# Attention block: split float32r weighting for the low key tiles of the upper query half, with the rotary work moved to its own buffers and rebalanced across VectorE, GpSimd and ScalarE

A Trainium2 kernel in raw Bass, reviewed for correctness before it was run.

## The reference

~~~python
import numpy as np
import jax
import jax.numpy as jnp
def _softmax(x, axis=-1):
    return jax.nn.softmax(x, axis=axis)
def _gelu(x):
    return jax.nn.gelu(x, approximate=True)
def _silu(x):
    return jax.nn.silu(x)
def _sigmoid(x):
    return jax.nn.sigmoid(x)
def _layernorm(x, axis=-1, eps=1e-05):
    m = jnp.mean(x, axis=axis, keepdims=True)
    v = jnp.var(x, axis=axis, keepdims=True)
    return (x - m) / jnp.sqrt(v + eps)
def _scatter_add(tgt, idx, src, axis=0):
    return tgt.at[idx].add(src)
def _segment_sum(src, seg, n):
    return jax.ops.segment_sum(src, seg, n)
kernel_name = 'mk_seq_postln_d1_jaxref_r8_8416f4'
def setup_inputs(seed: int=0):
    np.random.seed(seed)
    _w = jnp.asarray
    def _L0_attn_setup():
        import jax, jax.numpy as jnp
        import numpy as np
        INFTY_APPROX = 1e+30
        ROTARY_BASE = 10000.0
        D_HEAD = 128
        def rope(x, base=ROTARY_BASE):
            *_, length, width = x.shape
            half = width // 2
            positions = jnp.arange(length)[:, None].astype(jnp.float32)
            ang_freqs = jnp.power(base, -jnp.arange(half) / half)[None, :]
            radians = positions * ang_freqs
            cos = jnp.cos(radians).astype(x.dtype)[None, None]
            sin = jnp.sin(radians).astype(x.dtype)[None, None]
            even, odd = jnp.split(x, 2, axis=-1)
            return jnp.concatenate([even * cos - odd * sin, even * sin + odd * cos], axis=-1)
        key = jax.random.key(seed)
        ks = jax.random.split(key, 5)
        B, T, M, H, D = (2, 256, 128, 8, D_HEAD)
        x = jax.random.normal(ks[0], (B, T, M), dtype=jnp.float32)
        scale = M ** (-0.5)
        wq = jax.random.normal(ks[1], (M, H, D), dtype=jnp.float32) * scale
        wk = jax.random.normal(ks[2], (M, H, D), dtype=jnp.float32) * scale
        wv = jax.random.normal(ks[3], (M, H, D), dtype=jnp.float32) * scale
        wo = jax.random.normal(ks[4], (H, D, M), dtype=jnp.float32) * scale
        return {'x': x, 'wq': wq, 'wk': wk, 'wv': wv, 'wo': wo}
    _L0_attn_in = _L0_attn_setup()
    def _L0_ffn_setup():
        import jax, jax.numpy as jnp
        import numpy as np
        EPS = 1e-12
        def rms_norm(t, gamma):
            n = jnp.maximum(jnp.linalg.norm(t, axis=-1, keepdims=True), EPS)
            scale = jnp.sqrt(jnp.asarray(t.shape[-1], t.dtype))
            return t / n * scale * gamma
        key = jax.random.key(seed)
        ks = jax.random.split(key, 4)
        b, s, d = (4, 512, 128)
        e, t = (8, 64)
        hidden = 4 * d
        return {'x': jax.random.normal(ks[0], (b, s, d), dtype=jnp.float32), 'gamma_x': jnp.ones((d,), dtype=jnp.float32), 'gamma_slot': jnp.ones((d,), dtype=jnp.float32), 'slot_embeds': jax.random.normal(ks[1], (e, t, d), dtype=jnp.float32), 'w1': jax.random.normal(ks[2], (d, hidden), dtype=jnp.float32) * (1.0 / np.sqrt(d)), 'w2': jax.random.normal(ks[3], (hidden, d), dtype=jnp.float32) * (1.0 / np.sqrt(hidden))}
    _L0_ffn_in = _L0_ffn_setup()
    _d = {'L0_attn_x': _L0_attn_in['x'], 'L0_attn_wq': _L0_attn_in['wq'], 'L0_attn_wk': _L0_attn_in['wk'], 'L0_attn_wv': _L0_attn_in['wv'], 'L0_attn_wo': _L0_attn_in['wo'], 'L0_ffn_gamma_x': _L0_ffn_in['gamma_x'], 'L0_ffn_gamma_slot': _L0_ffn_in['gamma_slot'], 'L0_ffn_slot_embeds': _L0_ffn_in['slot_embeds'], 'L0_ffn_w1': _L0_ffn_in['w1'], 'L0_ffn_w2': _L0_ffn_in['w2']}
    _x0 = _d['L0_attn_x']
    _d['L0_attn_x'] = jax.random.normal(jax.random.fold_in(jax.random.key(seed), 1), (8, 1024, 128), dtype=_x0.dtype)
    del _x0
    return _d
def reference(L0_attn_x, L0_attn_wq, L0_attn_wk, L0_attn_wv, L0_attn_wo, L0_ffn_gamma_x, L0_ffn_gamma_slot, L0_ffn_slot_embeds, L0_ffn_w1, L0_ffn_w2):
    def _L0_attn_ref(x, wq, wk, wv, wo):
        import jax, jax.numpy as jnp
        import numpy as np
        INFTY_APPROX = 1e+30
        ROTARY_BASE = 10000.0
        D_HEAD = 128
        def rope(x, base=ROTARY_BASE):
            *_, length, width = x.shape
            half = width // 2
            positions = jnp.arange(length)[:, None].astype(jnp.float32)
            ang_freqs = jnp.power(base, -jnp.arange(half) / half)[None, :]
            radians = positions * ang_freqs
            cos = jnp.cos(radians).astype(x.dtype)[None, None]
            sin = jnp.sin(radians).astype(x.dtype)[None, None]
            even, odd = jnp.split(x, 2, axis=-1)
            return jnp.concatenate([even * cos - odd * sin, even * sin + odd * cos], axis=-1)
        B, T, M = x.shape
        q = jnp.einsum('bim,mhd->bhid', x, wq)
        k = jnp.einsum('bim,mhd->bhid', x, wk)
        v = jnp.einsum('bim,mhd->bhid', x, wv)
        q = rope(q)
        k = rope(k)
        s = jnp.einsum('bhid,bhjd->bhij', q, k) / jnp.asarray(D_HEAD, q.dtype)
        i = jnp.arange(T)[:, None]
        j = jnp.arange(T)[None, :]
        mask = (i < j)[None, None]
        s = s - jnp.asarray(INFTY_APPROX, s.dtype) * mask
        p = jax.nn.softmax(s, axis=-1)
        o = jnp.einsum('bhij,bhjd->bhid', p, v)
        return jnp.einsum('bhid,hdm->bim', o, wo)
    def _L0_ffn_ref(x, gamma_x, gamma_slot, slot_embeds, w1, w2):
        import jax, jax.numpy as jnp
        import numpy as np
        EPS = 1e-12
        def rms_norm(t, gamma):
            n = jnp.maximum(jnp.linalg.norm(t, axis=-1, keepdims=True), EPS)
            scale = jnp.sqrt(jnp.asarray(t.shape[-1], t.dtype))
            return t / n * scale * gamma
        b, s, d = x.shape
        e, t, _ = slot_embeds.shape
        xn = rms_norm(x, gamma_x)
        se = rms_norm(slot_embeds, gamma_slot)
        logits = jnp.einsum('bsd,etd->bset', xn, se)
        dispatch = jax.nn.softmax(logits, axis=1)
        slots = jnp.einsum('bsd,bset->betd', xn, dispatch)
        h = jax.nn.gelu(slots @ w1, approximate=False)
        processed = h @ w2
        combine = jax.nn.softmax(logits.reshape(b, s, e * t), axis=-1)
        out = jnp.einsum('bnd,bsn->bsd', processed.reshape(b, e * t, d), combine)
        return out
    x = L0_attn_x
    x = _layernorm(x + _L0_attn_ref(x, L0_attn_wq, L0_attn_wk, L0_attn_wv, L0_attn_wo), axis=-1)
    x = _layernorm(x + _L0_ffn_ref(x, L0_ffn_gamma_x, L0_ffn_gamma_slot, L0_ffn_slot_embeds, L0_ffn_w1, L0_ffn_w2), axis=-1)
    return x
_drawn_inputs = setup_inputs
def setup_inputs(seed=0):
    import zlib
    import numpy as np
    out = dict(_drawn_inputs(seed))
    spreads = {'L0_ffn_gamma_x': (1.0, 0.2), 'L0_ffn_gamma_slot': (1.0, 0.2)}
    factors = {}
    for name, (base, spread) in spreads.items():
        noise = np.random.default_rng([zlib.crc32(name.encode()), seed]).standard_normal(out[name].shape)
        drawn = base * np.exp(spread * noise) if base else spread * noise
        out[name] = jnp.asarray(drawn.astype(out[name].dtype))
    for name, factor in factors.items():
        out[name] = (out[name] * factor).astype(out[name].dtype)
    return out
~~~

## The kernel before

This version passed the check below.

Parts that the change does not touch are left out, as marked.

~~~python
from contextlib import ExitStack
import numpy as np
import concourse.bass as bass
from concourse import mybir
P = 128
BANK = 512
ALU = mybir.AluOpType
ACT = mybir.ActivationFunctionType
AX = mybir.AxisListType
F32 = mybir.dt.float32
F32R = mybir.dt.float32r
BF16 = mybir.dt.bfloat16
ROTARY_BASE = 10000.0
MASKED = -1e30
LN_EPS = 1e-5
WQ_HI, WQ_LO, WK_HI, WK_LO = range(4)
class Scope:
    def __init__(self, nc, ctx):
        self.nc, self.ctx = nc, ctx
    def sb(self, name, shape, dt):
        return self.ctx.enter_context(self.nc.sbuf_tensor(name, shape, dt))
    def ps(self, name, shape):
        return self.ctx.enter_context(self.nc.psum_tensor(name, shape, F32))
    def sem(self, name):
        return self.ctx.enter_context(self.nc.semaphore(name))
def matmul_split(pe, out, stat_hi, stat_lo, mov_hi, mov_lo, start, stop):
    pe.matmul(out, stat_hi, mov_hi, start=start, stop=False, skip_group_check=True)
    pe.matmul(out, stat_hi, mov_lo, start=False, stop=False, skip_group_check=True)
    return pe.matmul(out, stat_lo, mov_hi, start=False, stop=stop, skip_group_check=True)
def wait_apart(eng, sem, value, ticks):
    eng.wait_ge(sem, value)
    eng.sem_inc(ticks, 1)
# ... lines 33 to 41 left out
def prepare_block(nc, x, wq, wk, wv, wo, kept):
    B, T, M = x.shape
    H = wq.shape[1]
    NT = T // P
    with ExitStack() as ctx:
# ... lines 47 to 71 left out
        def _(act):
# ... lines 73 to 75 left out
            act.wait_ge(x_turned, 1)
            act.activation(kept.x_whole[:, :], ps_x[:, :], ACT.Copy).then_inc(x_copied, 1)
            act.wait_ge(x_copied, 1)
            act.activation(kept.x_t[:, 0, :], kept.x_whole[:, :], ACT.Copy).then_inc(x_hi, 1)
            act.wait_ge(wv_turned, 1)
            act.activation(wv_t[:, :, :], ps_w[:, 0, :].rearrange("p (h m) -> p h m", h=H),
                           ACT.Copy).then_inc(wv_copied, 1)
            act.wait_ge(wvo_made, 1)
            act.activation(kept.wvo[:, :, :], ps_w[:, 1, :].rearrange("p (h m) -> p h m", h=H),
                           ACT.Copy).then_inc(wvo_copied, 1)
        @block.vector
        def _(dve):
            for i, (hi, lo, scale) in enumerate(((WQ_HI, WQ_LO, 1.0 / P), (WK_HI, WK_LO, 1.0))):
                dve.wait_ge(w_landed[i], 16)
                raw = w_raw[:, i, :].rearrange("p (h d) -> p h d", h=H)
                dve.tensor_scalar(kept.w[:, :, hi, :], raw, scale, None, ALU.mult).then_inc(qk_split, 1)
                dve.wait_ge(qk_split, 2 * i + 1)
                dve.scalar_tensor_tensor(kept.w[:, :, lo, :], raw, scale, f32(kept.w[:, :, hi, :]),
                                         ALU.mult, ALU.subtract).then_inc(qk_split, 1)
                if i == 0:
                    dve.wait_ge(x_hi, 1)
                    dve.tensor_tensor(kept.x_t[:, 1, :], kept.x_whole[:, :], f32(kept.x_t[:, 0, :]),
                                      ALU.subtract).then_inc(x_lo, 1)
        @block.tensor
        def _(pe):
# ... lines 101 to 120 left out
    return np.concatenate([cos, cos]), np.concatenate([-sin, sin])
SLOT_TILES = ((7,), (6,), (5,), (4,), (3, 2), (1, 0))
TILES = (7, 6, 5, 4, 3, 2, 1, 0)
TURN_BANKS = tuple(
    [(s, [(t, 0, 4)]) if half == 0 else (s, [(t, 4, t + 1)])
     for s, t in enumerate((7, 6, 5, 4)) for half in range(2)]
    + [(4, [(3, 0, 4)]), (4, [(2, 0, 3)]), (5, [(1, 0, 2), (0, 0, 1)])])
NB_TURN = len(TURN_BANKS)
BANKS_HIGH = 8
FILLS = 9
F_V0 = 3
F_S7, F_S6, F_Q, F_K, F_S5, F_S4, F_V, F_S32, F_S10, F_S7_NEXT, F_S6_NEXT = range(4, 15)
SCORE_FILLS = (F_S7, F_S6, F_S5, F_S4, F_S32, F_S10)
def attention_block(nc, x, kept, rope_c, rope_s, y_t, B, H, T):
    NT = T // P
    D = P
    assert NT == 8 and H % 2 == 0
    width = {t: P * (t + 1) for t in TILES}
    p_at, at = {}, 0
# ... lines 140 to 143 left out
    K_ALL, Q_FIRST, Q_REST = range(3)
    PARTS = ((1, slice(0, T)), (0, slice(6 * P, T)), (0, slice(0, 6 * P)))
    with ExitStack() as ctx:
        s = Scope(nc, ctx)
        rope = s.sb("rope", [P, 2, T], F32)
        w_in = [s.sb(f"w_in{i}", [P, 4, D], F32R) for i in range(2)]
        wvo_in = [s.sb(f"wvo_in{i}", [P, D], F32) for i in range(2)]
        x_in = [s.sb(f"x_in{i}", [P, 2, T], F32R) for i in range(2)]
        xw_in = [s.sb(f"xw_in{i}", [P, T], F32) for i in range(2)]
        qk = [[s.sb(f"{n}{i}", [P, 2, T], F32R) for n in "qk"] for i in range(2)]
        v_in = [s.sb(f"v{i}", [P, T], F32) for i in range(2)]
        unrot = [s.sb(f"unrot_{n}", [P, T], F32) for n in "qk"]
        swapped = [s.sb(f"swapped_{n}", [P, T], F32) for n in "qk"]
        probs = s.sb("probs", [P, at], F32)
        pt = [s.sb("pt_low", [P, 4, BANK], F32), s.sb("pt_high", [P, 8, BANK], F32)]
        y_out = s.sb("y_out", [P, T], F32)
        neg_max = s.sb("neg_max", [P, 2, NT], F32)
        sums = s.sb("sums", [P, 2, NT], F32)
        inv = s.sb("inv", [P, 2, NT], F32)
        ident = s.sb("ident1", [P, P], F32)
        ident_b = s.sb("ident_b", [P, P], BF16)
        mask_b = s.sb("mask_b", [P, P], BF16)
        zeros_b = s.sb("zeros_b", [P, BANK], BF16)
        ps_slot = s.ps("ps_slot", [P, 2, T])
        ps_turn = s.ps("ps_turn", [P, 2, BANK])
# ... lines 169 to 172 left out
        rope_landed = s.sem("rope_landed")
        w_landed = [s.sem(f"w_landed{i}") for i in range(2)]
        x_landed = [s.sem(f"x_landed_a{i}") for i in range(2)]
        filled = s.sem("filled")
        turned = s.sem("turned")
        pv_done = s.sem("pv_done")
        maxed = s.sem("maxed")
        inverted = s.sem("inverted")
        v_copied = s.sem("v_copied")
        q_mul, k_cos = s.sem("q_mul"), s.sem("k_cos")
        k_sin = s.sem("k_sin")
        rotated = [s.sem(f"rotated_{n}") for n in ("k", "q_first", "q_rest")]
        hi_made = [s.sem(f"hi_made_{n}") for n in ("k", "q_first", "q_rest")]
        lo_made = [s.sem(f"lo_made_{n}") for n in ("k", "q_first", "q_rest")]
        exped = s.sem("exped")
        qk_raw, turn_copied = s.sem("qk_raw"), s.sem("turn_copied")
        y_copied, y_free = s.sem("y_copied"), s.sem("y_free")
        normed = s.sem("normed")
        swap_landed = [s.sem(f"swap_landed_{n}") for n in "qk"]
        def slot(fill, par):
            return ps_slot[:, (fill + par * FILLS - 1) % 2, :]
        def turn_views(bank_no, par):
            at = 0
            bank = (bank_no + par * NB_TURN) % 2
            for t, j0, j1 in TURN_BANKS[bank_no][1]:
                c = (t % 4) * P
                src = ps_turn[:, bank, at:at + (j1 - j0) * P].rearrange("p (j c) -> p j c", c=P)
                yield pt[t // 4][:, j0:j1, c:c + P], src
                at += (j1 - j0) * P
        block = ctx.enter_context(nc.Block())
        @block.sync
        def _(sp):
            def load_w(head, par):
                sp.dma_start(f32(w_in[par][:, :, :]), f32(kept.w[:, head, :, :])).then_inc(w_landed[par], 16)
                sp.dma_start(wvo_in[par][:, :], kept.wvo[:, head, :]).then_inc(w_landed[par], 16)
            def load_x(par):
                sp.dma_start(f32(x_in[par][:, :, :]), f32(kept.x_t[:, :, :])).then_inc(x_landed[par], 16)
                sp.dma_start(xw_in[par][:, :], kept.x_whole[:, :]).then_inc(x_landed[par], 16)
            def load_x_rows(batch):
                sp.dma_start(kept.x_rows[:, :, :], x[batch, :, :].rearrange("(t p) m -> p t m", p=P))\
                  .then_inc(x_rows_landed, 16)
            def swap(which, raw_count):
                sp.wait_ge(qk_raw, raw_count)
                for half in range(2):
                    sp.dma_start(swapped[which][64 * half:64 * half + 64, :],
                                 unrot[which][64 - 64 * half:128 - 64 * half, :]).then_inc(swap_landed[which], 16)
            load_w(0, 0)
            load_x(0)
            sp.dma_start(rope[:, 0, :], rope_c).then_inc(rope_landed, 16)
            sp.dma_start(rope[:, 1, :], rope_s).then_inc(rope_landed, 16)
            swap(0, 1)
            swap(1, 2)
# ... lines 225 to 259 left out
        def _(pool):
            pool.memset(ident[:, :], 0.0).then_inc(consts, 1)
            pool.memset(ident_b[:, :], 0.0).then_inc(consts, 1)
            pool.memset(mask_b[:, :], 0.0).then_inc(consts, 1)
            pool.memset(zeros_b[:, :], 0.0).then_inc(consts, 1)
            pool.memset(y_out[:, :], 0.0).then_inc(y_free, 1)
            pool.wait_ge(consts, 4)
            for m in (ident, ident_b):
                pool.affine_select(out=m[:, :], in_=m[:, :], compare_op=ALU.not_equal, fill=1.0,
                                   base=0, pattern=[[-1, P]], channel_multiplier=1).then_inc(consts, 1)
            pool.affine_select(out=mask_b[:, :], in_=mask_b[:, :], compare_op=ALU.is_ge, fill=MASKED,
                               base=0, pattern=[[-1, P]], channel_multiplier=1).then_inc(consts, 1)
            def mul_sin_k(count):
                wait_apart(pool, swap_landed[1], count * 32, ticks)
                pool.tensor_tensor(swapped[1][:, :], swapped[1][:, :], rope[:, 1, :], ALU.mult).then_inc(k_sin, 1)
            def norm(head_no, par, slot_no):
                wait_apart(pool, inverted, head_no * 6 + slot_no + 1, ticks)
                for t in SLOT_TILES[slot_no]:
                    tile = probs[:, p_at[t]:p_at[t] + width[t]]
                    pool.tensor_scalar(tile, tile, inv[:, par, stat_col[t]:stat_col[t] + 1], 1.0,
                                       ALU.mult, ALU.mult).then_inc(normed, 1)
            pool.wait_ge(rope_landed, 32)
            mul_sin_k(1)
            norm(0, 0, 0)
            norm(0, 0, 1)
            def head(head_no, par):
                norm(head_no, par, 2)
                norm(head_no, par, 3)
                mul_sin_k(head_no + 2)
                norm(head_no, par, 4)
                norm(head_no, par, 5)
                norm(head_no + 1, 1 - par, 0)
                norm(head_no + 1, 1 - par, 1)
            with pool.Fori(0, B) as b:
                wait_apart(pool, x_hi, b + 1, ticks)
                pool.tensor_tensor(kept.x_t[:, 1, :], kept.x_whole[:, :], f32(kept.x_t[:, 0, :]),
                                   ALU.subtract).then_inc(x_lo, 1)
                with pool.Fori(0, H // 2) as pair:
                    for par in range(2):
                        head(b * H + pair * 2 + par, par)
        @block.scalar
        def _(act):
            def exp(head_no, par, slot_no):
                for i, t in enumerate(SLOT_TILES[slot_no]):
                    c = stat_col[t]
                    act.wait_ge(maxed, head_no * NT + c + 1)
                    src = slot(SCORE_FILLS[slot_no], par)[:, i * BANK:i * BANK + width[t]]
                    last = act.activation(probs[:, p_at[t]:p_at[t] + width[t]], src, ACT.Exp,
                                          bias=neg_max[:, par, c:c + 1], accum_out=sums[:, par, c:c + 1])
                last.then_inc(exped, 1)
            def raw(which, fill_no, fill, par):
                act.wait_ge(filled, fill_no)
                act.activation(unrot[which][:, :], slot(fill, par), ACT.Copy).then_inc(qk_raw, 1)
            def split_hi(part, par, count):
                act.wait_ge(rotated[part], count)
                which, cols = PARTS[part]
                act.activation(qk[par][which][:, 0, cols], unrot[which][:, cols], ACT.Copy).then_inc(hi_made[part], 1)
            def copy_turn(head_no, par, bank_no):
                act.wait_ge(turned, head_no * NB_TURN + bank_no + 1)
                for dst, src in turn_views(bank_no, par):
                    last = act.activation(dst, src, ACT.Copy)
                last.then_inc(turn_copied, 1)
            act.sem_inc(turn_copied, 2)
            act.sem_inc(y_copied, 1)
            raw(0, 1, 1, 0)
            raw(1, 2, 2, 0)
# ... lines 326 to 330 left out
            def head(head_no, par):
                nxt = 1 - par
                for part in (K_ALL, Q_FIRST, Q_REST):
                    act.wait_ge(lo_made[part], head_no + 1)
                raw(0, head_no * FILLS + F_Q, F_Q, par)
                raw(1, head_no * FILLS + F_K, F_K, par)
                copy_turn(head_no, par, 0)
                exp(head_no, par, 2)
                copy_turn(head_no, par, 1)
                copy_turn(head_no, par, 2)
                copy_turn(head_no, par, 3)
                exp(head_no, par, 3)
                copy_turn(head_no, par, 4)
                copy_turn(head_no, par, 5)
                copy_turn(head_no, par, 6)
                copy_turn(head_no, par, 7)
                exp(head_no, par, 4)
                split_hi(K_ALL, nxt, head_no + 2)
                exp(head_no, par, 5)
                split_hi(Q_FIRST, nxt, head_no + 2)
                copy_turn(head_no, par, 8)
                copy_turn(head_no, par, 9)
                copy_turn(head_no, par, 10)
                split_hi(Q_REST, nxt, head_no + 2)
                exp(head_no + 1, nxt, 0)
                exp(head_no + 1, nxt, 1)
            with act.Fori(0, B) as b:
                act.wait_ge(x_turned, b + 1)
                for par in range(2):
                    act.wait_ge(x_landed[par], b * (16 * H) + 32)
                for half in range(2):
                    act.activation(kept.x_whole[:, half * BANK:(half + 1) * BANK], ps_turn[:, half, :],
                                   ACT.Copy).then_inc(x_copied, 1)
                act.wait_ge(x_copied, b * 2 + 2)
                act.activation(kept.x_t[:, 0, :], kept.x_whole[:, :], ACT.Copy).then_inc(x_hi, 1)
                with act.Fori(0, H // 2) as pair:
                    for par in range(2):
# ... lines 368 to 370 left out
                act.activation(y_out[:, :].rearrange("p (g c) -> p g c", g=2), ps_y[:, :, :],
                               ACT.Copy).then_inc(y_copied, 1)
        @block.vector
        def _(dve):
            dve.wait_ge(rope_landed, 32)
            def rowmax(head_no, par, slot_no):
                fill = SCORE_FILLS[slot_no]
                dve.wait_ge(filled, head_no * FILLS + fill)
                for i, t in enumerate(SLOT_TILES[slot_no]):
                    c = stat_col[t]
                    dve.tensor_reduce(neg_max[:, par, c:c + 1], slot(fill, par)[:, i * BANK:i * BANK + width[t]],
                                      AX.X, ALU.max, negate=True).then_inc(maxed, 1)
            def invert(head_no, par, slot_no):
                dve.wait_ge(exped, head_no * 6 + slot_no + 1)
                c = stat_col[SLOT_TILES[slot_no][0]]
                n = len(SLOT_TILES[slot_no])
                dve.reciprocal(inv[:, par, c:c + n], sums[:, par, c:c + n]).then_inc(inverted, 1)
            def rotate_mul_cos(which, count):
                dve.wait_ge(swap_landed[which], count * 32)
                dve.tensor_tensor(unrot[which][:, :], unrot[which][:, :], rope[:, 0, :], ALU.mult)\
                   .then_inc((q_mul, k_cos)[which], 1)
            def rotate_mul_sin_q():
                dve.tensor_tensor(swapped[0][:, :], swapped[0][:, :], rope[:, 1, :], ALU.mult).then_inc(q_mul, 1)
            def rotate_add(part, count):
                if part == K_ALL:
                    dve.wait_ge(k_cos, count)
                    dve.wait_ge(k_sin, count)
                else:
                    dve.wait_ge(q_mul, count * 2)
                which, cols = PARTS[part]
                dve.tensor_tensor(unrot[which][:, cols], unrot[which][:, cols], swapped[which][:, cols],
                                  ALU.add).then_inc(rotated[part], 1)
            def split_lo(part, par, count):
                dve.wait_ge(hi_made[part], count)
                which, cols = PARTS[part]
                dve.tensor_tensor(qk[par][which][:, 1, cols], unrot[which][:, cols], f32(qk[par][which][:, 0, cols]),
                                  ALU.subtract).then_inc(lo_made[part], 1)
            def first_tiles(head_no, par):
                rotate_add(Q_REST, head_no + 1)
                rowmax(head_no, par, 0)
                rowmax(head_no, par, 1)
                split_lo(Q_REST, par, head_no + 1)
                invert(head_no, par, 0)
                invert(head_no, par, 1)
            def copy_v(fill_no, fill, par, v_par):
                dve.wait_ge(filled, fill_no)
                dve.tensor_copy(v_in[v_par][:, :], slot(fill, par)).then_inc(v_copied, 1)
            rotate_mul_cos(0, 1)
            rotate_mul_sin_q()
            rotate_mul_cos(1, 1)
            rotate_add(K_ALL, 1)
            rotate_add(Q_FIRST, 1)
            copy_v(F_V0, F_V0, 0, 0)
            split_lo(K_ALL, 0, 1)
            split_lo(Q_FIRST, 0, 1)
            first_tiles(0, 0)
            def head(head_no, par):
                nxt = 1 - par
                rowmax(head_no, par, 2)
                invert(head_no, par, 2)
                rowmax(head_no, par, 3)
                rotate_mul_cos(0, head_no + 2)
                invert(head_no, par, 3)
                rotate_mul_sin_q()
                copy_v(head_no * FILLS + F_V, F_V, par, nxt)
                rowmax(head_no, par, 4)
                rotate_mul_cos(1, head_no + 2)
                invert(head_no, par, 4)
                rotate_add(K_ALL, head_no + 2)
                rowmax(head_no, par, 5)
                rotate_add(Q_FIRST, head_no + 2)
                invert(head_no, par, 5)
                split_lo(K_ALL, nxt, head_no + 2)
                split_lo(Q_FIRST, nxt, head_no + 2)
                first_tiles(head_no + 1, nxt)
            with dve.Fori(0, B) as b:
                with dve.Fori(0, H // 2) as pair:
                    for par in range(2):
                        head(b * H + pair * 2 + par, par)
        @block.tensor
        def _(pe):
            pe.wait_ge(consts, 7)
            def project_qk(which, w_par, fill, par):
                hi, lo = ((WQ_HI, WQ_LO), (WK_HI, WK_LO))[which]
                for c in range(2):
# ... lines 456 to 482 left out
            def turn(b, head_no, par, slot_no):
                c = max(stat_col[t] for t in SLOT_TILES[slot_no])
                pe.wait_ge(normed, head_no * NT + c + 1)
                if slot_no == 0:
                    pe.wait_ge(x_copied, b * 2 + 2)
                for bank_no, (from_slot, parts) in enumerate(TURN_BANKS):
                    if from_slot != slot_no:
                        continue
                    pe.wait_ge(turn_copied, head_no * NB_TURN + bank_no + 1)
                    bank, at = (bank_no + par * NB_TURN) % 2, 0
                    for t, j0, j1 in parts:
                        for j in range(j0, j1):
                            last = pe.transpose(ps_turn[:, bank, at:at + P],
                                                probs[:, p_at[t] + j * P:p_at[t] + (j + 1) * P], ident[:, :])
                            at += P
                    last.then_inc(turned, 1)
            def weigh(par, g, j_first, j_end):
                for j in range(j_first, j_end):
                    c0 = max(0, j - 4 * g) * P
                    last = pe.matmul(ps_y[:, g, c0:BANK], v_in[par][:, j * P:(j + 1) * P], pt[g][:, j, c0:BANK],
                                     start=False, stop=False, skip_group_check=True)
                return last
            def zero_y():
                for g in range(2):
                    pe.matmul(ps_y[:, g, :], zeros_b[:, 0:P], zeros_b[:, :], start=True, stop=False,
                              skip_group_check=True)
            pe.wait_ge(w_landed[0], 32)
            pe.wait_ge(x_landed[0], 32)
            project_qk(0, 0, 1, 0)
            project_qk(1, 0, 2, 0)
            pe.wait_ge(qk_raw, 1)
            project_v(0, F_V0, 0)
            pe.wait_ge(lo_made[K_ALL], 1)
            pe.wait_ge(lo_made[Q_FIRST], 1)
            scores(0, 0, F_S7, 0)
            pe.wait_ge(v_copied, 1)
            scores(0, 1, F_S6, 0)
            def head(b, head_no, par, inputs):
# ... lines 521 to 526 left out
                project_qk(1, nxt, F_K, par)
                pe.wait_ge(qk_raw, head_no * 2 + 3)
                pe.wait_ge(lo_made[Q_REST], head_no + 1)
                scores(par, 2, F_S5, par)
                turn(b, head_no, par, 0)
                pe.wait_ge(qk_raw, head_no * 2 + 4)
                scores(par, 3, F_S4, par)
                turn(b, head_no, par, 1)
                pe.wait_ge(exped, head_no * 6 + 3)
                project_v(nxt, F_V, par)
                turn(b, head_no, par, 2)
                pe.wait_ge(exped, head_no * 6 + 4)
                scores(par, 4, F_S32, par)
                turn(b, head_no, par, 3)
                pe.wait_ge(v_copied, head_no + 2)
                scores(par, 5, F_S10, par)
                pe.wait_ge(turn_copied, head_no * NB_TURN + 2 + BANKS_HIGH)
                weigh(par, 1, 0, 4)
                turn(b, head_no, par, 4)
                weigh(par, 1, 4, 8)
                turn(b, head_no, par, 5)
                pe.wait_ge(lo_made[K_ALL], head_no + 2)
                pe.wait_ge(lo_made[Q_FIRST], head_no + 2)
                pe.wait_ge(exped, head_no * 6 + 5)
                scores(nxt, 0, F_S7_NEXT, par)
                pe.wait_ge(exped, head_no * 6 + 6)
                scores(nxt, 1, F_S6_NEXT, par)
                pe.wait_ge(turn_copied, head_no * NB_TURN + 2 + NB_TURN)
                weigh(par, 0, 0, 4).then_inc(pv_done, 1)
            with pe.Fori(0, B) as b:
                pe.wait_ge(x_rows_landed, b * 16 + 16)
                pe.wait_ge(turn_copied, b * (H * NB_TURN) + 2)
                for t in range(NT):
                    last = pe.transpose(ps_turn[:, t // 4, t % 4 * P:(t % 4 + 1) * P], kept.x_rows[:, t, :],
# ... lines 561 to 569 left out
ROW_TILES = ((0,), (1,), (2,), (3,), (4, 5), (6, 7), (8, 9), (10, 11))
FFN_FILLS = 12
F_D0, F_D1, F_D2, F_D3, F_TOKENS, F_C0, F_C1, F_C2, F_C3, F_H01, F_H23, F_ZT = range(1, 13)
F_ROWS = (F_D0, F_D1, F_D2, F_D3, F_C0, F_C1, F_C2, F_C3)
def ffn_block(nc, x, y_t, gamma_x, gamma_slot, slots, w1, w2, out):
    B, T, D = x.shape
    N = slots.shape[0] * slots.shape[1]
    F = w1.shape[1]
    NT, NC, FC = T // P, N // P, F // P
    assert D == P and N == BANK and F == BANK and NT == 8 and B % 2 == 0 and B >= 4
    with ExitStack() as ctx:
# ... lines 581 to 640 left out
        def slot(fill):
            return ps_slot[:, (fill - 1) % 2, :]
        def count(b, fill):
            return b * FFN_FILLS + (2 + fill)
        def row_tile(i, k):
# ... lines 646 to 649 left out
        def disp_view(bank_no):
            c, half = bank_no // 2, bank_no % 2
            return disp[:, 4 * half:4 * half + 4, c * P:(c + 1) * P]
        def comb_view(bank_no, part):
            t = bank_no - 8
            return comb[:, part, :, t * P:(t + 1) * P]
# ... lines 656 to 685 left out
        def _(pool):
# ... lines 687 to 695 left out
            def step(ins, base):
                Steps.at += 1
                ins.then_inc(ln_step, 1)
                wait_apart(pool, ln_step, base + Steps.at, ticks)
            def mean_rstd(which, base):
                step(pool.tensor_scalar(neg_mean[:, which, :], mv[:, which, :, 0], -1.0, 1.0, ALU.mult, ALU.mult), base)
                step(pool.tensor_scalar(power[:, which, :], mv[:, which, :, 1], LN_EPS, 1.0, ALU.add, ALU.mult), base)
                step(pool.tensor_tensor(rstd[:, which, :], power[:, which, :], minus_half[:, :], ALU.pow), base)
            def first_norm(stats_count, base):
                wait_apart(pool, stats_b, stats_count, ticks)
                mean_rstd(0, base)
                step(pool.tensor_tensor(rms[:, :], mv[:, 0, :, 1], rstd[:, 0, :], ALU.mult), base)
                step(pool.tensor_tensor(rms[:, :], rms[:, :], rstd[:, 0, :], ALU.mult), base)
                step(pool.tensor_scalar(rms[:, :], rms[:, :], 1e-24 / D, 1.0, ALU.max, ALU.mult), base)
                step(pool.tensor_tensor(rms[:, :], rms[:, :], minus_half[:, :], ALU.pow), base)
                pool.tensor_tensor(z_scale[:, :], rms[:, :], rstd[:, 0, :], ALU.mult).then_inc(norm1_known, 1)
            def second_norm(b, base):
                wait_apart(pool, stats2_b, b + 1, ticks)
                mean_rstd(1, base)
            def output_rows(b):
                wait_apart(pool, out_free, b * 16 + 1, ticks)
                for t in range(NT):
                    pool.tensor_scalar(out_row[:, t, :], res2[:, t, :], neg_mean[:, 1, t:t + 1],
                                       rstd[:, 1, t:t + 1], ALU.add, ALU.mult).then_inc(out_made, 1)
            def norm_rows(b, i):
                wait_apart(pool, inverted, b * 12 + i + 1, ticks)
                _, row = row_tile(i, 0)
                pool.tensor_scalar(row, row, inv[:, i:i + 1], 1.0, ALU.mult, ALU.mult).then_inc(normed, 1)
            pool.wait_ge(setup, NC)
            step(pool.tensor_scalar(rms[:, 0:NC], rms[:, 0:NC], 1e-24, 1.0, ALU.max, ALU.mult), 0)
# ... lines 726 to 757 left out
        def _(act):
            def exp(b, k):
                for i in ROW_TILES[k]:
                    act.wait_ge(maxed, b * 12 + i + 1)
# ... lines 762 to 766 left out
            def copy_disp(b, bank_no):
                wait_turned(b, bank_no)
                act.activation(disp_view(bank_no), turn_src(bank_no), ACT.Copy).then_inc(disp_act, 1)
            def split_comb(b, step):
                for bank_no in (2 * step, 2 * step + 1):
                    wait_turned(b, bank_no)
                    act.activation(comb_view(bank_no, 0), turn_src(bank_no), ACT.Copy).then_inc(turn_hi, 1)
            def split_zt(fill_count, fill):
                act.wait_ge(filled, fill_count)
                act.activation(z_t[:, 0, :], slot(fill), ACT.Copy).then_inc(zt_hi, 1)
            def split_proc(b):
                act.wait_ge(proc_summed, b + 1)
                act.activation(proc[:, 0, :], ps_acc[:, 1, :], ACT.Copy).then_inc(proc_hi, 1)
            def copy_out(b, half):
                act.wait_ge(out_summed, b * 2 + (half + 1))
                act.activation(o_t[:, half * BANK:(half + 1) * BANK], ps_acc[:, half, :], ACT.Copy).then_inc(o_copied, 1)
            def gelu(b, fill, half):
                act.wait_ge(filled, count(b, fill))
                for i in range(2):
                    act.activation(hid[:, 2 * half + i, :], slot(fill)[:, i * BANK:(i + 1) * BANK],
# ... lines 787 to 823 left out
        def _(dve):
            dve.wait_ge(w_landed, 80)
            for c in range(NC):
                dve.tensor_tensor_reduce(se_sq[:, c, :], se_raw[:, c, :], se_raw[:, c, :], 1.0, 0.0,
                                         ALU.mult, ALU.add, rms[:, c:c + 1]).then_inc(setup, 1)
            dve.tensor_tensor(gamma_both[:, :], gammas[:, 0:1], gammas[:, 1:2], ALU.mult).then_inc(setup, 1)
            dve.tensor_copy(w1_s[:, 0, :], w1_raw[:, :]).then_inc(setup, 1)
            def add1(fill_count, fill, adds):
# ... lines 832 to 835 left out
            def add2(par, adds):
# ... lines 837 to 839 left out
                dve.tensor_tensor(res2[:, :, :], ps_acc[:, :, :].rearrange("p h (t m) -> p (h t) m", m=D),
                                  x1[par][:, :, :], ALU.add).then_inc(added2, 1)
            def row_stats(which, adds):
                src, added, tiles_done, done = ((res, added1, stats_a, stats_b), (res2, added2, stats2_a, stats2_b))[which]
                dve.wait_ge(added, adds)
# ... lines 845 to 862 left out
            def split_zt(splits, fill):
                dve.wait_ge(zt_hi, splits)
                dve.tensor_tensor(z_t[:, 1, :], slot(fill), f32(z_t[:, 0, :]), ALU.subtract).then_inc(zt_lo, 1)
            def rowmax(b, k):
                dve.wait_ge(filled, count(b, F_ROWS[k]))
                for i in ROW_TILES[k]:
                    src, _ = row_tile(i, k)
                    dve.tensor_reduce(neg_max[:, i:i + 1], src, AX.X, ALU.max, negate=True).then_inc(maxed, 1)
            def invert(b, k):
                dve.wait_ge(exped, b * 8 + (k + 1))
                i, n = ROW_TILES[k][0], len(ROW_TILES[k])
# ... lines 874 to 877 left out
            def split_comb(b, step):
                for bank_no in (2 * step, 2 * step + 1):
                    dve.wait_ge(turn_hi, b * 8 + (bank_no - 8 + 1))
                    dve.tensor_tensor(comb_view(bank_no, 1), turn_src(bank_no), f32(comb_view(bank_no, 0)),
                                      ALU.subtract).then_inc(turn_lo, 1)
            def split_slot_in(b):
                dve.wait_ge(slots_summed, b + 1)
                dve.tensor_scalar(slot_in[:, 0, :], ps_acc[:, 0, :], gammas[:, 0:1], None,
                                  ALU.mult).then_inc(slot_in_hi, 1)
                dve.wait_ge(slot_in_hi, b + 1)
                dve.scalar_tensor_tensor(slot_in[:, 1, :], ps_acc[:, 0, :], gammas[:, 0:1],
                                         f32(slot_in[:, 0, :]), ALU.mult, ALU.subtract).then_inc(slot_in_lo, 1)
            def split_proc(b):
                dve.wait_ge(proc_hi, b + 1)
                dve.tensor_tensor(proc[:, 1, :], ps_acc[:, 1, :], f32(proc[:, 0, :]), ALU.subtract).then_inc(proc_lo, 1)
            add1(1, F_TOKENS, 1)
            row_stats(0, 1)
            dve.wait_ge(setup, NC + 2)
            dve.tensor_tensor(w1_s[:, 1, :], w1_raw[:, :], f32(w1_s[:, 0, :]), ALU.subtract).then_inc(setup, 1)
            dve.wait_ge(turned, 1)
            dve.tensor_scalar(se_t[:, 0, :], ps_turn[:, 0, :], gamma_both[:, 0:1], None, ALU.mult).then_inc(setup, 1)
            dve.wait_ge(setup, NC + 4)
            dve.scalar_tensor_tensor(se_t[:, 1, :], ps_turn[:, 0, :], gamma_both[:, 0:1], f32(se_t[:, 0, :]),
                                     ALU.mult, ALU.subtract).then_inc(turn_lo, 1)
            dve.memset(neg_max[:, :], 0.0).then_inc(turn_lo, 1)
            dve.wait_ge(turn_lo, 2)
            z_rows(0, 1)
            split_zt(1, F_ZT)
# ... lines 906 to 956 left out
        def _(pe):
            pe.wait_ge(consts, 3)
            def transposes(dst, src, done):
                for t in range(NT):
                    last = pe.transpose(dst(t), src[:, t * P:(t + 1) * P], ident[:, :])
# ... lines 962 to 978 left out
            def turn(b, k):
                for bank_no in (2 * k, 2 * k + 1):
                    i, blocks = (k, bank_no % 2 * 4) if k < 4 else (bank_no - 4, 0)
                    pe.wait_ge(normed, b * 12 + (i + 1))
                    if bank_no < 2:
                        pe.wait_ge(turn_lo, b * 8 + (bank_no + 1))
                    elif bank_no < 10:
                        pe.wait_ge((disp_act, disp_dve)[bank_no % 2], b * 4 + bank_no // 2)
                    else:
                        pe.wait_ge(turn_lo, b * 8 + (bank_no - 10 + 3))
                    _, row = row_tile(i, k)
                    for j in range(4):
# ... lines 991 to 1005 left out
            def out_half(b, half):
                if half == 0:
                    pe.wait_ge(proc_lo, b + 1)
                    pe.wait_ge(turn_lo, b * 8 + 10)
                sum_out(half)
            def turn_out(b):
# ... lines 1012 to 1030 left out
            def batch(b, par, first, ahead):
                pe.wait_ge(zt_lo, b + 1)
                if first:
                    pe.wait_ge(turn_lo, 2)
                    pe.wait_ge(added1, 1)
                rows(0)
# ... lines 1037 to 1102 left out
def build(nc, x, wq, wk, wv, wo, gamma_x, gamma_slot, slots, w1, w2, rope_c, rope_s, out):
    B, T, M = x.shape
    H = wq.shape[1]
    y_t = nc.dram_tensor("y_t", (B, M, T), F32, kind="Internal").ap()
# ... lines 1107 to 1111 left out
_INS = ["L0_attn_x", "L0_attn_wq", "L0_attn_wk", "L0_attn_wv", "L0_attn_wo", "L0_ffn_gamma_x",
        "L0_ffn_gamma_slot", "L0_ffn_slot_embeds", "L0_ffn_w1", "L0_ffn_w2"]
def kernel(**inputs):
# ... lines 1115 to 1120 left out
    args = [nc.dram_tensor(n, a.shape, mybir.dt.from_np(a.dtype), kind="ExternalInput").ap()
            for n, a in arrays.items()]
    out = nc.dram_tensor("out_0", shape, F32, kind="ExternalOutput").ap()
# ... lines 1124 to 1127 left out
~~~

## The change

The probability-times-value products of query tiles 4 to 7 against key tiles 0 to 3 move from plain fp32 matmuls to three float32r matmuls on high and low parts. The parts are held in `pt_split` and `v_low`: ScalarE writes the high part of the probabilities, and VectorE writes their low part and both parts of the values. To make room on VectorE, GpSimd takes the sine product for q as well as k. The rotary result goes to a new buffer `rot`, so the cosine product can start as soon as the raw projection is copied.

~~~diff
--- before.py
+++ after.py
@@ -126,8 +126,9 @@
      for s, t in enumerate((7, 6, 5, 4)) for half in range(2)]
     + [(4, [(3, 0, 4)]), (4, [(2, 0, 3)]), (5, [(1, 0, 2), (0, 0, 1)])])
 NB_TURN = len(TURN_BANKS)
 BANKS_HIGH = 8
+SPLIT_BANKS = (0, 2, 4, 6)
 FILLS = 9
 F_V0 = 3
 F_S7, F_S6, F_Q, F_K, F_S5, F_S4, F_V, F_S32, F_S10, F_S7_NEXT, F_S6_NEXT = range(4, 15)
 SCORE_FILLS = (F_S7, F_S6, F_S5, F_S4, F_S32, F_S10)
@@ -151,12 +152,16 @@
         x_in = [s.sb(f"x_in{i}", [P, 2, T], F32R) for i in range(2)]
         xw_in = [s.sb(f"xw_in{i}", [P, T], F32) for i in range(2)]
         qk = [[s.sb(f"{n}{i}", [P, 2, T], F32R) for n in "qk"] for i in range(2)]
         v_in = [s.sb(f"v{i}", [P, T], F32) for i in range(2)]
+        v_low = s.sb("v_low", [P, 2, BANK], F32R)
         unrot = [s.sb(f"unrot_{n}", [P, T], F32) for n in "qk"]
+        rot = [s.sb(f"rot_{n}", [P, T], F32) for n in "qk"]
         swapped = [s.sb(f"swapped_{n}", [P, T], F32) for n in "qk"]
         probs = s.sb("probs", [P, at], F32)
-        pt = [s.sb("pt_low", [P, 4, BANK], F32), s.sb("pt_high", [P, 8, BANK], F32)]
+        pt_low = s.sb("pt_low", [P, 4, BANK], F32)
+        pt_split = s.sb("pt_split", [P, 2, 4, BANK], F32R)
+        pt_high = s.sb("pt_high", [P, 4, BANK], F32)
         y_out = s.sb("y_out", [P, T], F32)
         neg_max = s.sb("neg_max", [P, 2, NT], F32)
         sums = s.sb("sums", [P, 2, NT], F32)
         inv = s.sb("inv", [P, 2, NT], F32)
@@ -178,10 +183,11 @@
         pv_done = s.sem("pv_done")
         maxed = s.sem("maxed")
         inverted = s.sem("inverted")
         v_copied = s.sem("v_copied")
-        q_mul, k_cos = s.sem("q_mul"), s.sem("k_cos")
-        k_sin = s.sem("k_sin")
+        cos_made = [s.sem(f"cos_made_{n}") for n in "qk"]
+        sin_made = [s.sem(f"sin_made_{n}") for n in "qk"]
+        v_hi, v_lo, turn_lo = s.sem("v_hi"), s.sem("v_lo"), s.sem("turn_lo")
         rotated = [s.sem(f"rotated_{n}") for n in ("k", "q_first", "q_rest")]
         hi_made = [s.sem(f"hi_made_{n}") for n in ("k", "q_first", "q_rest")]
         lo_made = [s.sem(f"lo_made_{n}") for n in ("k", "q_first", "q_rest")]
         exped = s.sem("exped")
@@ -190,15 +196,20 @@
         normed = s.sem("normed")
         swap_landed = [s.sem(f"swap_landed_{n}") for n in "qk"]
         def slot(fill, par):
             return ps_slot[:, (fill + par * FILLS - 1) % 2, :]
-        def turn_views(bank_no, par):
+        def turn_views(bank_no, par, part=0):
             at = 0
             bank = (bank_no + par * NB_TURN) % 2
             for t, j0, j1 in TURN_BANKS[bank_no][1]:
                 c = (t % 4) * P
                 src = ps_turn[:, bank, at:at + (j1 - j0) * P].rearrange("p (j c) -> p j c", c=P)
-                yield pt[t // 4][:, j0:j1, c:c + P], src
+                if t < 4:
+                    yield pt_low[:, j0:j1, c:c + P], src
+                elif j0 == 0:
+                    yield pt_split[:, part, :, c:c + P], src
+                else:
+                    yield pt_high[:, j0 - 4:j1 - 4, c:c + P], src
                 at += (j1 - j0) * P
         block = ctx.enter_context(nc.Block())
         @block.sync
         def _(sp):
@@ -268,25 +279,28 @@
                 pool.affine_select(out=m[:, :], in_=m[:, :], compare_op=ALU.not_equal, fill=1.0,
                                    base=0, pattern=[[-1, P]], channel_multiplier=1).then_inc(consts, 1)
             pool.affine_select(out=mask_b[:, :], in_=mask_b[:, :], compare_op=ALU.is_ge, fill=MASKED,
                                base=0, pattern=[[-1, P]], channel_multiplier=1).then_inc(consts, 1)
-            def mul_sin_k(count):
-                wait_apart(pool, swap_landed[1], count * 32, ticks)
-                pool.tensor_tensor(swapped[1][:, :], swapped[1][:, :], rope[:, 1, :], ALU.mult).then_inc(k_sin, 1)
+            def mul_sin(which, count):
+                wait_apart(pool, swap_landed[which], count * 32, ticks)
+                pool.tensor_tensor(swapped[which][:, :], swapped[which][:, :], rope[:, 1, :],
+                                   ALU.mult).then_inc(sin_made[which], 1)
             def norm(head_no, par, slot_no):
                 wait_apart(pool, inverted, head_no * 6 + slot_no + 1, ticks)
                 for t in SLOT_TILES[slot_no]:
                     tile = probs[:, p_at[t]:p_at[t] + width[t]]
                     pool.tensor_scalar(tile, tile, inv[:, par, stat_col[t]:stat_col[t] + 1], 1.0,
                                        ALU.mult, ALU.mult).then_inc(normed, 1)
             pool.wait_ge(rope_landed, 32)
-            mul_sin_k(1)
+            mul_sin(0, 1)
+            mul_sin(1, 1)
             norm(0, 0, 0)
             norm(0, 0, 1)
             def head(head_no, par):
                 norm(head_no, par, 2)
                 norm(head_no, par, 3)
-                mul_sin_k(head_no + 2)
+                mul_sin(0, head_no + 2)
+                mul_sin(1, head_no + 2)
                 norm(head_no, par, 4)
                 norm(head_no, par, 5)
                 norm(head_no + 1, 1 - par, 0)
                 norm(head_no + 1, 1 - par, 1)
@@ -312,9 +326,9 @@
                 act.activation(unrot[which][:, :], slot(fill, par), ACT.Copy).then_inc(qk_raw, 1)
             def split_hi(part, par, count):
                 act.wait_ge(rotated[part], count)
                 which, cols = PARTS[part]
-                act.activation(qk[par][which][:, 0, cols], unrot[which][:, cols], ACT.Copy).then_inc(hi_made[part], 1)
+                act.activation(qk[par][which][:, 0, cols], rot[which][:, cols], ACT.Copy).then_inc(hi_made[part], 1)
             def copy_turn(head_no, par, bank_no):
                 act.wait_ge(turned, head_no * NB_TURN + bank_no + 1)
                 for dst, src in turn_views(bank_no, par):
                     last = act.activation(dst, src, ACT.Copy)
@@ -344,12 +358,12 @@
                 copy_turn(head_no, par, 5)
                 copy_turn(head_no, par, 6)
                 copy_turn(head_no, par, 7)
                 exp(head_no, par, 4)
+                exp(head_no, par, 5)
+                copy_turn(head_no, par, 8)
                 split_hi(K_ALL, nxt, head_no + 2)
-                exp(head_no, par, 5)
                 split_hi(Q_FIRST, nxt, head_no + 2)
-                copy_turn(head_no, par, 8)
                 copy_turn(head_no, par, 9)
                 copy_turn(head_no, par, 10)
                 split_hi(Q_REST, nxt, head_no + 2)
                 exp(head_no + 1, nxt, 0)
@@ -385,27 +399,32 @@
                 c = stat_col[SLOT_TILES[slot_no][0]]
                 n = len(SLOT_TILES[slot_no])
                 dve.reciprocal(inv[:, par, c:c + n], sums[:, par, c:c + n]).then_inc(inverted, 1)
             def rotate_mul_cos(which, count):
-                dve.wait_ge(swap_landed[which], count * 32)
-                dve.tensor_tensor(unrot[which][:, :], unrot[which][:, :], rope[:, 0, :], ALU.mult)\
-                   .then_inc((q_mul, k_cos)[which], 1)
-            def rotate_mul_sin_q():
-                dve.tensor_tensor(swapped[0][:, :], swapped[0][:, :], rope[:, 1, :], ALU.mult).then_inc(q_mul, 1)
+                dve.wait_ge(qk_raw, count * 2 - 1 + which)
+                dve.tensor_tensor(rot[which][:, :], unrot[which][:, :], rope[:, 0, :], ALU.mult)\
+                   .then_inc(cos_made[which], 1)
             def rotate_add(part, count):
-                if part == K_ALL:
-                    dve.wait_ge(k_cos, count)
-                    dve.wait_ge(k_sin, count)
-                else:
-                    dve.wait_ge(q_mul, count * 2)
                 which, cols = PARTS[part]
-                dve.tensor_tensor(unrot[which][:, cols], unrot[which][:, cols], swapped[which][:, cols],
+                dve.wait_ge(cos_made[which], count)
+                dve.wait_ge(sin_made[which], count)
+                dve.tensor_tensor(rot[which][:, cols], rot[which][:, cols], swapped[which][:, cols],
                                   ALU.add).then_inc(rotated[part], 1)
             def split_lo(part, par, count):
                 dve.wait_ge(hi_made[part], count)
                 which, cols = PARTS[part]
-                dve.tensor_tensor(qk[par][which][:, 1, cols], unrot[which][:, cols], f32(qk[par][which][:, 0, cols]),
+                dve.tensor_tensor(qk[par][which][:, 1, cols], rot[which][:, cols], f32(qk[par][which][:, 0, cols]),
                                   ALU.subtract).then_inc(lo_made[part], 1)
+            def split_v(head_no, par):
+                dve.wait_ge(v_copied, head_no + 1)
+                dve.tensor_copy(v_low[:, 0, :], v_in[par][:, 0:BANK]).then_inc(v_hi, 1)
+                dve.wait_ge(v_hi, head_no + 1)
+                dve.tensor_tensor(v_low[:, 1, :], v_in[par][:, 0:BANK], f32(v_low[:, 0, :]),
+                                  ALU.subtract).then_inc(v_lo, 1)
+            def split_turn(head_no, par, bank_no):
+                dve.wait_ge(turn_copied, head_no * NB_TURN + (bank_no + 3))
+                for (hi, src), (lo, _) in zip(turn_views(bank_no, par, 0), turn_views(bank_no, par, 1)):
+                    dve.tensor_tensor(lo, src, f32(hi), ALU.subtract).then_inc(turn_lo, 1)
             def first_tiles(head_no, par):
                 rotate_add(Q_REST, head_no + 1)
                 rowmax(head_no, par, 0)
                 rowmax(head_no, par, 1)
@@ -415,9 +434,8 @@
             def copy_v(fill_no, fill, par, v_par):
                 dve.wait_ge(filled, fill_no)
                 dve.tensor_copy(v_in[v_par][:, :], slot(fill, par)).then_inc(v_copied, 1)
             rotate_mul_cos(0, 1)
-            rotate_mul_sin_q()
             rotate_mul_cos(1, 1)
             rotate_add(K_ALL, 1)
             rotate_add(Q_FIRST, 1)
             copy_v(F_V0, F_V0, 0, 0)
@@ -425,22 +443,26 @@
             split_lo(Q_FIRST, 0, 1)
             first_tiles(0, 0)
             def head(head_no, par):
                 nxt = 1 - par
+                split_v(head_no, par)
+                rotate_mul_cos(0, head_no + 2)
                 rowmax(head_no, par, 2)
+                rotate_mul_cos(1, head_no + 2)
                 invert(head_no, par, 2)
                 rowmax(head_no, par, 3)
-                rotate_mul_cos(0, head_no + 2)
+                split_turn(head_no, par, 0)
                 invert(head_no, par, 3)
-                rotate_mul_sin_q()
+                split_turn(head_no, par, 2)
                 copy_v(head_no * FILLS + F_V, F_V, par, nxt)
                 rowmax(head_no, par, 4)
-                rotate_mul_cos(1, head_no + 2)
+                split_turn(head_no, par, 4)
                 invert(head_no, par, 4)
+                rowmax(head_no, par, 5)
+                split_turn(head_no, par, 6)
+                invert(head_no, par, 5)
                 rotate_add(K_ALL, head_no + 2)
-                rowmax(head_no, par, 5)
                 rotate_add(Q_FIRST, head_no + 2)
-                invert(head_no, par, 5)
                 split_lo(K_ALL, nxt, head_no + 2)
                 split_lo(Q_FIRST, nxt, head_no + 2)
                 first_tiles(head_no + 1, nxt)
             with dve.Fori(0, B) as b:
@@ -488,8 +510,10 @@
                 for bank_no, (from_slot, parts) in enumerate(TURN_BANKS):
                     if from_slot != slot_no:
                         continue
                     pe.wait_ge(turn_copied, head_no * NB_TURN + bank_no + 1)
+                    if bank_no - 2 in SPLIT_BANKS:
+                        pe.wait_ge(turn_lo, head_no * 4 + bank_no // 2)
                     bank, at = (bank_no + par * NB_TURN) % 2, 0
                     for t, j0, j1 in parts:
                         for j in range(j0, j1):
                             last = pe.transpose(ps_turn[:, bank, at:at + P],
@@ -497,10 +521,16 @@
                             at += P
                     last.then_inc(turned, 1)
             def weigh(par, g, j_first, j_end):
                 for j in range(j_first, j_end):
+                    own = slice(j * P, (j + 1) * P)
+                    if g == 1 and j < 4:
+                        last = matmul_split(pe, ps_y[:, g, :], v_low[:, 0, own], v_low[:, 1, own],
+                                            pt_split[:, 0, j, :], pt_split[:, 1, j, :], False, False)
+                        continue
                     c0 = max(0, j - 4 * g) * P
-                    last = pe.matmul(ps_y[:, g, c0:BANK], v_in[par][:, j * P:(j + 1) * P], pt[g][:, j, c0:BANK],
+                    probs_t = pt_high[:, j - 4, c0:BANK] if g else pt_low[:, j, c0:BANK]
+                    last = pe.matmul(ps_y[:, g, c0:BANK], v_in[par][:, own], probs_t,
                                      start=False, stop=False, skip_group_check=True)
                 return last
             def zero_y():
                 for g in range(2):
@@ -540,8 +570,10 @@
                 turn(b, head_no, par, 3)
                 pe.wait_ge(v_copied, head_no + 2)
                 scores(par, 5, F_S10, par)
                 pe.wait_ge(turn_copied, head_no * NB_TURN + 2 + BANKS_HIGH)
+                pe.wait_ge(turn_lo, head_no * 4 + 4)
+                pe.wait_ge(v_lo, head_no + 1)
                 weigh(par, 1, 0, 4)
                 turn(b, head_no, par, 4)
                 weigh(par, 1, 4, 8)
                 turn(b, head_no, par, 5)
~~~

## The check

The check is the build for the chip, then a run in the instruction-level simulator with its race detector on. The run must end, and the outputs must be finite and agree with the reference within bounds. The ways it can end:

A. it passes
B. a data race: two accesses to the same memory (SBUF, PSUM or DRAM) that nothing orders, a PSUM bank conflict among them
C. a semaphore race: a wait that different increments can meet, or an increment or clear that is not ordered with a wait and can change what the wait sees
D. deadlock or hang: instructions wait on each other for ever, whether the build finds the cycle, the simulator stops, or the run times out
E. NaN or inf turns up in an output or on the way
F. wrong values: finite, but they differ from the reference by more than the check allows
G. a read of memory that was never written or still holds another tile's data, or an access out of bounds
H. the build refuses the kernel: no space, an operand or instruction that the hardware rules do not allow, or a check of the builder such as low-precision accumulation
I. the chip stops the program with an error

## The review, before the run

**Transpose banks (`ps_turn`).** VectorE is a new second reader of banks 0, 2, 4 and 6.
- `split_turn` waits `turn_copied` for `head_no * NB_TURN + (bank_no + 3)`. With the initial 2, bank n of head h brings the count to 11h + n + 3, so ScalarE has finished reading.
- PSUM bank n is next written by turn n+2. For n+2 = 2, 4, 6, 8 PE waits `turn_lo` for 4h+1 to 4h+4, which are the counts after splits 0, 2, 4 and 6.
- The x transposes at a batch start follow the last of these waits in PE order. No two engines share a bank.

**`pt_split`.** The high part is ordered by `turn_copied`, the low part by `pe.wait_ge(turn_lo, head_no * 4 + 4)`. ScalarE's next write waits for `turned` of the next head, which PE raises after `weigh(par, 1, 0, 4)` and after its `turn_lo` wait. Tiles 4 to 7 fill columns 0 to 511 of all four key blocks, so nothing unwritten is read. `pt_high` is indexed by `j - 4` on both sides, and `c0` skips its unwritten triangle.

**`v_low`, single buffered.** `split_v` of head h+1 follows `rowmax(head_no, par, 0)` in `first_tiles`, which waits for fill 9h+13. PE issues that fill after both g=1 weighings of head h. The read of `v_in` waits on `v_copied`, the low part waits on `v_hi`, and PE waits on `v_lo`.

**`unrot`, `rot`, `swapped`.**
- `qk_raw` is 2h+3 after q and 2h+4 after k. `count * 2 - 1 + which` with count h+2 gives exactly these.
- ScalarE rewrites `unrot` only after `lo_made` of all parts. Behind that stand `cos_made` (VectorE's read) and `sin_made`, hence GpSimd's wait on 32 per pair of swap DMAs.
- `rot` is overwritten after VectorE has waited on every `hi_made`. Its own `split_lo` reads are ordered through `lo_made`, ScalarE and `qk_raw`.
- The next swap DMA needs the next `qk_raw`, which lies behind every `rotate_add` that read `swapped`.

**Deadlock, one head.** The risky additions are PE waiting on VectorE inside `turn`.
- Turn 2 needs split 0. That sits behind `invert` 2 (exp 2, which ScalarE runs after copy 0) and `rowmax` 3 (scores issued before turn 2).
- Turn 4 needs split 2, behind exp 3 and copy 3.
- Turn 6 needs split 4, behind V and S32, both issued earlier.
- Turn 8 and the weighing need split 6, behind exp 4 and S10, both available.
- ScalarE's `exp` 5 now precedes `split_hi(K_ALL)`, which agrees with VectorE's `invert` 5 before `rotate_add(K_ALL)`. Copy 8 sits ahead of the split, so bank 10 can proceed.
- GpSimd reaches `norm` 4 after two swaps that depend only on `qk_raw`. No cycle is found, and the prologue unwinds the same way.

**Counts.** Slot order for `exped`, `maxed`, `inverted`, `normed` and `filled` is unchanged. `turn_lo` has one writer and four increments per head. `sin_made` and `cos_made` each have one writer and one increment per head.

**Space.** The visible attention buffers come to about 165 KB per partition, and the kept ones by their uses to about 37 KB. The sum is near 202,000 bytes. The Trainium skill's SBUF page gives about 208 KiB usable on trn2 (212,992 bytes), so it fits with roughly 11 KB left. PSUM is unchanged if `ps_y` is the two banks its indexing shows.

**Rules and numerics.** Each new VectorE op has at most one PSUM input. Both parts are written as F32R, the pattern already used for `comb`. The dropped low-by-low product is second order. `zero_y` has set the whole bank before the accumulating matmuls.

**Least trust.** Build details that are not visible: the new semaphore name `"turn_lo"`, since the FFN block has a variable of that name and names such as `"ident1"` and `"x_landed_a"` suggest collisions are avoided; the subtraction in a register expression; and the SBUF margin. None is shown to be a fault.

Chances: A 80%, B 4%, C 2%, D 3%, E 1%, F 2%, G 1%, H 6%, I 1%.

Forecast: A

## The result

The version passed the check.

## An earlier try

An earlier version of this change deadlocked:

~~~text
DeadlockException: Deadlock detected!
simulate(): machine quiescent with 7 timeline(s) still parked — deadlock:
  core 0 I-1076: parked on SemWait { wait: SyncWait { sync_type: semaphore, id: 149, ant_name: Some("exped"), wait_mode: sem_ge_reg, wait_value: None, wait_reg: Some("DVE_tmp_1073") }, receive_overhead_ns: 7 }
  core 0 I-1078: parked on DeviceAcquire { device: Engine { engine: DVE, component: WAIT_STAGE }, role: OTHER, parts: DeviceParts { mask: 65535, mode: 0 } }
  core 0 I-1515: parked on SemWait { wait: SyncWait { sync_type: semaphore, id: 154, ant_name: Some("normed"), wait_mode: sem_ge_reg, wait_value: None, wait_reg: Some("PE_tmp_1511") }, receive_overhead_ns: 12 }
  core 0 I-4417: parked on SemWait { wait: SyncWait { sync_type: semaphore, id: 127, ant_name: Some("filled"), wait_mode: sem_ge_reg, wait_value: None, wait_reg: Some("SP_tmp_207") }, receive_overhead_ns: 0 }
  core 0 I-614: parked on SemWait { wait: SyncWait { sync_type: semaphore, id: 131, ant_name: Some("inverted"), wait_mode: sem_ge_reg, wait_value: None, wait_reg: Some("Pool_tmp_611") }, receive_overhead_ns: 8 }
[cut]
~~~

From that version to this one:

~~~diff
--- before.py
+++ after.py
@@ -353,22 +353,22 @@
                 copy_turn(head_no, par, 1)
                 copy_turn(head_no, par, 2)
                 copy_turn(head_no, par, 3)
                 exp(head_no, par, 3)
                 copy_turn(head_no, par, 4)
                 copy_turn(head_no, par, 5)
                 copy_turn(head_no, par, 6)
                 copy_turn(head_no, par, 7)
                 exp(head_no, par, 4)
+                exp(head_no, par, 5)
+                copy_turn(head_no, par, 8)
                 split_hi(K_ALL, nxt, head_no + 2)
-                exp(head_no, par, 5)
                 split_hi(Q_FIRST, nxt, head_no + 2)
-                copy_turn(head_no, par, 8)
                 copy_turn(head_no, par, 9)
                 copy_turn(head_no, par, 10)
                 split_hi(Q_REST, nxt, head_no + 2)
                 exp(head_no + 1, nxt, 0)
                 exp(head_no + 1, nxt, 1)
             with act.Fori(0, B) as b:
                 act.wait_ge(x_turned, b + 1)
                 for par in range(2):
                     act.wait_ge(x_landed[par], b * (16 * H) + 32)
~~~

## Why

**Order between ScalarE and VectorE: the place where an earlier try failed.** The change moves VectorE's `rotate_add(K_ALL, head_no + 2)` behind `invert(head_no, par, 5)`.

The earlier try kept the old ScalarE order. There `split_hi(K_ALL, nxt, head_no + 2)` came first and `exp(head_no, par, 5)` after it.

- On ScalarE, `split_hi` waits for `rotated[K_ALL]`. VectorE raises that in `rotate_add`, which is behind `invert` 5.
- On VectorE, `invert` 5 waits for `exped` at `head_no * 6 + 6`. ScalarE raises that in `exp` 5, which is behind `split_hi`.

Neither can move. The log agrees: a VectorE wait on `exped`, a GpSimd wait on `inverted` and a PE wait on `normed`. They fit `invert` 5, `norm(head_no, par, 5)` and `turn(b, head_no, par, 5)`. The final version puts `exp` 5 before the split, and its run ends.

The fix also moved `copy_turn(head_no, par, 8)`. By code order that was not needed. The K_ALL and Q_FIRST splits depend on VectorE work that waits for no bank copy later than bank 6, so copy 8 would still be reached. This is not run on its own.

**`ps_turn`, now read by ScalarE and VectorE.** `ps_turn` has two physical banks, and transpose bank n shares one with bank n+2. `turn_copied` starts at 2, so `dve.wait_ge(turn_copied, head_no * NB_TURN + (bank_no + 3))` passes only after ScalarE's copy of bank n. An offset of 2 would let VectorE read the high part before it is written, and the PSUM bank beside ScalarE.

The next writer waits with `pe.wait_ge(turn_lo, head_no * 4 + bank_no // 2)`. Banks 2, 4, 6 and 8 wait for 4h+1 to 4h+4. Each split bank yields one view, so `turn_lo` rises by exactly four per head. Without that wait PE could overwrite the bank during the subtraction.

**`pt_split` and `v_low`, one copy each.** PE waits for `turn_lo` at 4h+4 and `v_lo` at h+1 before `weigh(par, 1, 0, 4)`. ScalarE's next write into `pt_split` waits for the next head's `turned`, which PE raises later in its order. `split_v` of head h+1 follows `rowmax(head_no + 1, nxt, 0)` in `first_tiles`. That waits for fill 9h+13, and PE issues this fill after `weigh(par, 1, 0, 4)` of head h. Placing `split_v` before that `rowmax` would take this wait out of its path, and the order would have to come from another one.

**`unrot`, `rot` and `swapped`.** `dve.wait_ge(qk_raw, count * 2 - 1 + which)` with count h+2 gives 2h+3 for q and 2h+4 for k, the counts after each copy. One less could let VectorE read `unrot` before that copy is done. `rotate_add` waits on `cos_made` and `sin_made`. ScalarE rewrites `unrot` only after all three `lo_made`, which lie behind both products.

**Numbers.** `weigh` keeps high-high, high-low and low-high products and drops only low-low. `zero_y`, whose call is in lines left out, starts both `ps_y` banks, so `False, False` accumulates after it.

**Not settled.** No run leaves out one of the new waits, so their need rests on code. The log prints register names instead of wait values, and no wait of ScalarE is among the lines printed before the cut. The SP wait on `filled` belongs to lines left out. The numerical margin and the exact SBUF margin are not shown.

## On a chip

The pass leaves open how the chip itself rounds the F32R parts and how fast the new split runs; nothing shown measures either. That VectorE and ScalarE never meet PE in one PSUM bank rests on the waits in the code and on the race detector. By the Trainium skill's PSUM page, a collision on the chip raises an error, mostly with wrong data, and does not stall; that page counts a ScalarE read against a VectorE read as well.

## The review in hindsight

The forecast was right. The deciding step was "ScalarE's `exp` 5 now precedes `split_hi(K_ALL)`, which agrees with VectorE's `invert` 5 before `rotate_add(K_ALL)`." That is the pair of orders on which the earlier try deadlocked, and the review found it without that run.

Two remarks are right but loosely put. "Copy 8 sits ahead of the split, so bank 10 can proceed" reads as if the position were needed. By code order bank 10 would proceed anyway, only later, because the splits ahead of it wait on nothing that bank 10 feeds.

The review also writes "PSUM bank n" and "Turn 2" for indices into `TURN_BANKS`. The buffer has only two banks, and `turn` counts slots. The counts are right, but a reader must translate them.

The least-trusted items were build matters: the semaphore name, the register expression and the space. The build accepted them all. The order between ScalarE and VectorE deserved that place more, since by code order a swap of two lines there is enough to hang the kernel.

## What to carry to other kernels

When work is moved on one engine's queue, list its waits and increments in the new order and lay them beside the queue of the engine at the other end. Two queues deadlock, even though every count is right, when each waits for a signal that the other raises behind its own wait. When a PSUM bank and 32-partition quadrant gains a reader on a second engine, the next writer there must be ordered behind that reader too, and the two readers kept apart from each other, with the offsets worked out in numbers for each bank.
